# Splitting the last output tile into two column halves, from the decode matmul through the final addition to the store

A Trainium2 kernel in raw Bass, reviewed for correctness before it was run.

## The reference

~~~python
import numpy as np
import jax
import jax.numpy as jnp
def _softmax(x, axis=-1):
    return jax.nn.softmax(x, axis=axis)
def _gelu(x):
    return jax.nn.gelu(x, approximate=True)
def _silu(x):
    return jax.nn.silu(x)
def _sigmoid(x):
    return jax.nn.sigmoid(x)
def _layernorm(x, axis=-1, eps=1e-05):
    m = jnp.mean(x, axis=axis, keepdims=True)
    v = jnp.var(x, axis=axis, keepdims=True)
    return (x - m) / jnp.sqrt(v + eps)
def _scatter_add(tgt, idx, src, axis=0):
    return tgt.at[idx].add(src)
def _segment_sum(src, seg, n):
    return jax.ops.segment_sum(src, seg, n)
kernel_name = 'mk_conv_preact_d1_conv_nchw384_r4_08fc31'
def setup_inputs(seed: int=0):
    np.random.seed(seed)
    _w = jnp.asarray
    def _rec_inputs():
        import jax
        import jax.numpy as jnp
        _gk = jax.random.key(seed)
        x = -0.0002221 + 1 * jax.random.normal(jax.random.fold_in(_gk, 1), (16, 96, 16, 16), jnp.float32)
        return x
    x = _rec_inputs()
    def _L0_conv_setup():
        import jax, jax.numpy as jnp
        import numpy as np
        BANDLIMIT = 0.5
        STEP_SCALE = 1.0
        LN_EPS = 1e-05
        def _layernorm(x, g, b):
            mu = jnp.mean(x, axis=-1, keepdims=True)
            xc = x - mu
            inv = jax.lax.rsqrt(jnp.mean(xc * xc, axis=-1, keepdims=True) + LN_EPS)
            return xc * inv * g + b
        key = jax.random.key(seed)
        ks = jax.random.split(key, 12)
        B, C, H, W = (16, 96, 16, 16)
        P = 48
        x = jax.random.normal(ks[0], (B, C, H, W), dtype=jnp.float32)
        ln1_g = 1.0 + 0.1 * jax.random.normal(ks[1], (C,), dtype=jnp.float32)
        ln1_b = 0.1 * jax.random.normal(ks[2], (C,), dtype=jnp.float32)
        lam_re = -(0.3 + jax.random.uniform(ks[3], (P,), dtype=jnp.float32))
        lam_im = jnp.pi * jnp.arange(P, dtype=jnp.float32)
        Lambda = jnp.stack([lam_re, lam_im], axis=-1)
        Bmat = jax.random.normal(ks[4], (P, C, 2), dtype=jnp.float32) / np.sqrt(C)
        Cmat = jax.random.normal(ks[5], (C, P, 2), dtype=jnp.float32) / np.sqrt(P)
        D = jax.random.normal(ks[6], (C,), dtype=jnp.float32)
        log_step = jax.random.uniform(ks[7], (P,), dtype=jnp.float32, minval=float(np.log(0.001)), maxval=float(np.log(0.1)))
        ln2_g = 1.0 + 0.1 * jax.random.normal(ks[8], (C,), dtype=jnp.float32)
        ln2_b = 0.1 * jax.random.normal(ks[9], (C,), dtype=jnp.float32)
        W_enc = jax.random.normal(ks[10], (2 * C, C), dtype=jnp.float32) / np.sqrt(C)
        W_dec = jax.random.normal(ks[11], (C, C), dtype=jnp.float32) / np.sqrt(C)
        return {'x': x, 'ln1_g': ln1_g, 'ln1_b': ln1_b, 'Lambda': Lambda, 'Bmat': Bmat, 'Cmat': Cmat, 'D': D, 'log_step': log_step, 'ln2_g': ln2_g, 'ln2_b': ln2_b, 'W_enc': W_enc, 'W_dec': W_dec}
    _L0_conv_all = _L0_conv_setup()
    _L0_conv_in = {k: v for k, v in _L0_conv_all.items() if k in ('ln1_g', 'ln1_b', 'Lambda', 'Bmat', 'Cmat', 'D', 'log_step', 'ln2_g', 'ln2_b', 'W_enc', 'W_dec')}
    del _L0_conv_all
    return {'x': x, 'L0_conv_ln1_g': _L0_conv_in['ln1_g'], 'L0_conv_ln1_b': _L0_conv_in['ln1_b'], 'L0_conv_Lambda': _L0_conv_in['Lambda'], 'L0_conv_Bmat': _L0_conv_in['Bmat'], 'L0_conv_Cmat': _L0_conv_in['Cmat'], 'L0_conv_D': _L0_conv_in['D'], 'L0_conv_log_step': _L0_conv_in['log_step'], 'L0_conv_ln2_g': _L0_conv_in['ln2_g'], 'L0_conv_ln2_b': _L0_conv_in['ln2_b'], 'L0_conv_W_enc': _L0_conv_in['W_enc'], 'L0_conv_W_dec': _L0_conv_in['W_dec']}
def reference(x, L0_conv_ln1_g, L0_conv_ln1_b, L0_conv_Lambda, L0_conv_Bmat, L0_conv_Cmat, L0_conv_D, L0_conv_log_step, L0_conv_ln2_g, L0_conv_ln2_b, L0_conv_W_enc, L0_conv_W_dec):
    import jax
    import jax.numpy as jnp
    def _L0_conv_ref(x, ln1_g, ln1_b, Lambda, Bmat, Cmat, D, log_step, ln2_g, ln2_b, W_enc, W_dec):
        import jax, jax.numpy as jnp
        import numpy as np
        BANDLIMIT = 0.5
        STEP_SCALE = 1.0
        LN_EPS = 1e-05
        def _layernorm(x, g, b):
            mu = jnp.mean(x, axis=-1, keepdims=True)
            xc = x - mu
            inv = jax.lax.rsqrt(jnp.mean(xc * xc, axis=-1, keepdims=True) + LN_EPS)
            return xc * inv * g + b
        Bsz, C, H, W = x.shape
        u = x.reshape(Bsz, C, H * W).transpose(0, 2, 1)
        fx = _layernorm(u, ln1_g, ln1_b)
        res = fx
        lam = Lambda[..., 0] + 1j * Lambda[..., 1]
        Bc = Bmat[..., 0] + 1j * Bmat[..., 1]
        Cc = Cmat[..., 0] + 1j * Cmat[..., 1]
        step = STEP_SCALE * jnp.exp(log_step)
        freqs = step / STEP_SCALE * jnp.abs(Lambda[..., 1]) / (2.0 * jnp.pi)
        mask = (freqs < BANDLIMIT * 0.5).astype(Cc.dtype)
        Cc = Cc * mask
        lam_bar = jnp.exp(lam * step)
        B_bar = ((lam_bar - 1.0) / lam)[:, None] * Bc
        Bu = jnp.einsum('ph,blh->blp', B_bar, fx.astype(B_bar.dtype))
        lam_el = jnp.broadcast_to(lam_bar, Bu.shape)
        def binop(a, b):
            return (a[0] * b[0], b[0] * a[1] + b[1])
        _, xs = jax.lax.associative_scan(binop, (lam_el, Bu), axis=1)
        y = 2.0 * jnp.real(jnp.einsum('hp,blp->blh', Cc, xs)) + D * fx
        y = jax.nn.gelu(y, approximate=False) + res
        fy = _layernorm(y, ln2_g, ln2_b)
        z = fy @ W_enc.T
        z1, z2 = jnp.split(z, 2, axis=-1)
        z = z1 * jax.nn.gelu(z2, approximate=False)
        y = z @ W_dec.T + fy
        return y.transpose(0, 2, 1).reshape(Bsz, C, H, W)
    def _gn(v, G=32, eps=1e-05):
        B_, C_, H_, W_ = v.shape
        g = v.reshape(B_, G, C_ // G, H_, W_)
        m = jnp.mean(g, axis=(2, 3, 4), keepdims=True)
        s = jnp.var(g, axis=(2, 3, 4), keepdims=True)
        return ((g - m) / jnp.sqrt(s + eps)).reshape(v.shape)
    def _ln_c(v, eps=1e-06):
        m = jnp.mean(v, axis=1, keepdims=True)
        s = jnp.var(v, axis=1, keepdims=True)
        return (v - m) / jnp.sqrt(s + eps)
    def _ln_t(v, eps=1e-05):
        m = jnp.mean(v, axis=-1, keepdims=True)
        s = jnp.var(v, axis=-1, keepdims=True)
        return (v - m) / jnp.sqrt(s + eps)
    def _to_tokens(v):
        B_, C_, H_, W_ = v.shape
        return v.reshape(B_, C_, H_ * W_).transpose(0, 2, 1)
    def _from_tokens(t, like):
        B_, C_, H_, W_ = like.shape
        return t.transpose(0, 2, 1).reshape(B_, C_, H_, W_)
    x = x + _L0_conv_ref(_gn(x), L0_conv_ln1_g, L0_conv_ln1_b, L0_conv_Lambda, L0_conv_Bmat, L0_conv_Cmat, L0_conv_D, L0_conv_log_step, L0_conv_ln2_g, L0_conv_ln2_b, L0_conv_W_enc, L0_conv_W_dec)
    return x
_drawn_inputs = setup_inputs
def setup_inputs(seed=0):
    import zlib
    import numpy as np
    out = dict(_drawn_inputs(seed))
    spreads = {}
    factors = {}
    for name, (base, spread) in spreads.items():
        noise = np.random.default_rng([zlib.crc32(name.encode()), seed]).standard_normal(out[name].shape)
        drawn = base * np.exp(spread * noise) if base else spread * noise
        out[name] = jnp.asarray(drawn.astype(out[name].dtype))
    for name, factor in factors.items():
        out[name] = (out[name] * factor).astype(out[name].dtype)
    return out
~~~

## The kernel before

This version passed the check below.

Parts that the change does not touch are left out, as marked.

~~~python
from contextlib import ExitStack
import concourse.bass as bass
from concourse import mybir
import numpy as np
ALU = mybir.AluOpType
ACT = mybir.ActivationFunctionType
F32 = mybir.dt.float32
BF16 = mybir.dt.bfloat16
I32 = mybir.dt.int32
B, C, L = 16, 96, 256
P2 = 96
T = 8
NA = L // T
HB = B // 2
HC = HB * L
RC = HB * NA
TILE = 512
NT = HC // TILE
RT = TILE // RC
CH = 128
NCH = HC // CH
QROW = 8
QSTRIP = 32
LOADS = ((0, 2), (2, 4), (4, 8), (8, 12), (12, 16))
WARM = (12, 1, 4, 3, 1, 2)
WARM_N = 256
GROUP = 3
NGRP = GROUP * L
FIRST_PM = 2
GN_EPS = 1e-5
LN_EPS = 1e-5
POWERS = list(range(T + 1)) + [2 * T, 4 * T, 8 * T, 16 * T]
NK = len(POWERS)
K16 = POWERS.index(2 * T)
NX = 6
NDBL = 4
TWO_PI_HI = 6.28125
TWO_PI_MID = 0.0019340515136718750
TWO_PI_LO = 2 * np.pi - TWO_PI_HI - TWO_PI_MID
PI_BELOW = 3.1415925
ROUND = 1.5 * 2.0 ** 23
RSQRT_SEED = float(0x5F1FFFF9)
RSQRT_SCALE = 64.0 / 9.0
(LR, LI, LS, RHO, NRHO, G1, B1, DD, G2, B2, KV) = range(11)
NS = KV + NK
(M_NM, M_GD, M_GV, M_P, M_ID, M_SW, M_B, M_BS, M_C, M_CS, M_B1, M_WD, M_WE) = [96 * i for i in range(13)]
M_Z = M_WE + 192
ZW = QROW - 1 + QSTRIP
NM = M_Z + ZW
N_EARLY = M_SW
def s5_block(nc, x, small, mats, mask_in, out):
    ctx = ExitStack()
    with ctx:
        def sb(name, shape, dt=F32):
            return ctx.enter_context(nc.sbuf_tensor(name, shape, dt))
        def sem(name):
            return ctx.enter_context(nc.semaphore(name))
# ... lines 58 to 64 left out
        fy = sb("fy", [C, 2, HC])
        res = sb("res", [C, 2, HC])
        Z = sb("Z", [P2, 2, HB, NA])
        zz, gz, ost = w, y2, sq
        sm = sb("sm", [96, NS])
        mt = sb("mt", [96, NM])
# ... lines 71 to 93 left out
        ps = ctx.enter_context(nc.psum_tensor("ps", [128, 8, TILE], F32))
# ... lines 95 to 132 left out
        inv_bcast = [sem("inv_bcast1"), sem("inv_bcast2")]
        fx_ready = sem("fx_ready")
        fy_ready = sem("fy_ready")
        u_done = sem("u_done")
        w_first = sem("w_first")
        w_local = [sem("w_local_a"), sem("w_local_b")]
        z_sum = sem("z_sum")
        z_seed = sem("z_seed")
        z_ready = sem("z_ready")
        y_done = sem("y_done")
        gl_ready = sem("gl_ready")
        y2_pool = sem("y2_pool")
        y2_vec = sem("y2_vec")
        enc_done = sem("enc_done")
        gz_ready = sem("gz_ready")
        zz_ready = sem("zz_ready")
        dec_done = sem("dec_done")
        res_ready = sem("res_ready")
        out_ready = sem("out_ready")
        stored = sem("stored")
        def bank(H, i):
            return ps[:, 4 * H + i, :]
        def cols(t, H, i, p=96):
            return t[0:p, H, TILE * i:TILE * (i + 1)]
        def rcols(t, H, b, p=96):
            return t[0:p, H, RC * b:RC * (b + 1)]
        def pair(t, j):
            return t.rearrange("c (b x) -> c b x", b=RT)[:, :, CH // RT * j:CH // RT * (j + 1)]
        def s(c, n=1):
            return sm[:, c:c + n]
        def m(c, n=96):
            return mt[:, c:c + n]
        (ANG, XK, NRND, RED, EXM, TMP, SIN, SH, SH2, CM1, COS, SSG, NSS, RK, RSIN, CU, SU, XCO, XSI,
         RSSG) = range(20)
        (STEP, Y1, TH, RE, EXP, REC, NEG, T1, T2, T3, T4, CRE, CIM, DEN, ABSI, MASK, MR, MI, EXP1, REC1, POS) = range(21)
        def tbl(k, n=NK, at=0):
            return tb[:, k, at:at + n]
        def scol(k):
            return sc[:, k:k + 1]
        Z1 = {(0, 0): (0, 0), (0, 1): (0, 2), (0, 2): (1, 1), (0, 3): (1, 3)} | {(1, i): (1, i) for i in range(NT)}
        Z2 = {(0, 0): (0, 1), (0, 1): (0, 3), (0, 2): (1, 2), (0, 3): (1, 0),
              (1, 0): (0, 0), (1, 1): (0, 2), (1, 2): (0, 1), (1, 3): (0, 3)}
        ZD = {(0, 0): (0, 0), (0, 1): (0, 2), (0, 2): (0, 1), (0, 3): (0, 3)} | {(1, i): (1, i) for i in range(NT)}
        block = ctx.enter_context(nc.Block())
        @block.sync
        def _(sp):
            for k, (first, last) in enumerate(LOADS):
                if last == B:
                    sp.dma_start(mt[:, N_EARLY:], mats[:, N_EARLY:]).then_inc(in_mats, 16)
                sp.dma_start(xs[:, first:last, :], x[:, first:last, :]).then_inc(in_x[k], 16)
            for n in range(2 * NT):
                H, i = divmod(n, NT)
                sp.wait_ge(out_ready, n + 1)
                sp.dma_start(out[:, 2 * n:2 * n + 2, :],
                             cols(ost, H, i).rearrange("c (n l) -> c n l", l=L)).then_inc(stored, 16)
            sp.wait_ge(stored, 16 * 2 * NT)
        @block.gpsimd
        def _(pool):
            n = [0]
            def chain(ins):
                n[0] += 1
                ins.then_inc(pool_chain, 1)
            def settle():
                pool.wait_ge(pool_chain, n[0])
            nc.gpsimd.memset(fx[96:97, :, :], 1.0).then_inc(ones_ready, 1)
            nc.gpsimd.memset(Z[:, :, :, 0:1], 0.0).then_inc(ones_ready, 1)
            def tt(o, a, b, op):
                chain(nc.gpsimd.tensor_tensor(o, a, b, op))
            def ts(o, a, s1, s2, op0, op1=None):
                if s2 is None:
                    chain(nc.gpsimd.tensor_scalar(o, a, s1, None, op0))
                else:
                    chain(nc.gpsimd.tensor_scalar(o, a, s1, s2, op0, op1))
            pool.wait_ge(in_small, 16)
            nc.gpsimd.tensor_tensor(db[:, :], s(DD), s(B1), ALU.mult).then_inc(db_ready, 1)
            pool.wait_ge(in_early, 16)
            nc.gpsimd.tensor_scalar(dm[:, :], m(M_ID), s(DD), None, ALU.mult).then_inc(dm_ready, 1)
            pool.wait_ge(angle_unit_ready, 1)
            ts(tbl(ANG), s(KV, NK), scol(TH), None, ALU.mult)
            settle()
            ts(tbl(NRND), tbl(ANG), 1 / (2 * np.pi), ROUND, ALU.mult, ALU.add)
            settle()
            ts(tbl(NRND), tbl(NRND), -ROUND, None, ALU.add)
            for part in (TWO_PI_HI, TWO_PI_MID, TWO_PI_LO):
                settle()
                ts(tbl(RED), tbl(NRND), -float(part), None, ALU.mult)
                settle()
                tt(tbl(ANG), tbl(RED), tbl(ANG), ALU.add)
            settle()
            nc.gpsimd.tensor_scalar(tbl(RED), tbl(ANG), PI_BELOW, -PI_BELOW, ALU.min,
                                    ALU.max).then_inc(angles_ready, 1)
            tt(scol(ABSI), scol(ABSI), scol(STEP), ALU.mult)
            settle()
            ts(scol(MASK), scol(ABSI), float(np.float32(2 * np.pi)) / 4, 2.0, ALU.is_lt, ALU.mult)
            pool.wait_ge(sines_ready, 2)
            tt(tbl(SH2), tbl(SH), tbl(SH), ALU.mult)
            settle()
            ts(tbl(CM1), tbl(SH2), -2.0, None, ALU.mult)
            settle()
            nc.gpsimd.tensor_scalar(tbl(COS), tbl(CM1), 1.0, None, ALU.add).then_inc(cos_ready, 1)
            nc.gpsimd.tensor_scalar(tbl(NSS), tbl(SIN), s(RHO), None, ALU.mult).then_inc(cos_ready, 1)
            pool.wait_ge(cos_ready, 2)
            tt(scol(MR), scol(MASK), s(NRHO), ALU.mult)
            ts(scol(MI), scol(MASK), -1.0, None, ALU.mult)
            ts(tbl(SSG), tbl(SIN), s(NRHO), None, ALU.mult)
            settle()
# ... lines 239 to 248 left out
            def combine(dst, mat_a, ca, mat_b, cb, n_mats):
                def mat(c):
                    return m(c).unsqueeze(1).broadcast_to([96, n_mats, 96])
                def coef(c):
                    return c.unsqueeze(2).broadcast_to([96, n_mats, 96])
                chain(nc.gpsimd.tensor_tensor(dst[:, 0], mat(mat_a), coef(ca), ALU.mult))
                chain(nc.gpsimd.tensor_tensor(dst[:, 1], mat(mat_b), coef(cb), ALU.mult))
                settle()
                return nc.gpsimd.tensor_tensor(dst[:, 0], dst[:, 0], dst[:, 1], ALU.add)
            def second_input(H):
                yv = y2[:, H, :].rearrange("c (m b) -> c b m", b=T)
                for i in (0, 2):
                    pool.wait_ge(gl_ready, NT * H + i + 1)
                    nc.gpsimd.tensor_tensor(
                        yv[:, RT * i:RT * (i + 1), :], cols(gl, H, i).rearrange("c (b m) -> c b m", b=RT),
                        cols(fx, H, i).rearrange("c (b m) -> c b m", b=RT), ALU.add).then_inc(y2_pool, 1)
            def residual(H):
                for i in range(NT):
                    pool.wait_ge(fy_ready, NT * H + i + 1)
                    nc.gpsimd.tensor_tensor(
                        cols(res, H, i), cols(fy, H, i),
                        xs[:, HB * H + 2 * i:HB * H + 2 * i + 2, :].rearrange("c n l -> c (n l)"),
                        ALU.add).then_inc(res_ready, 1)
            combine(yl, M_C, tbl(CU, T), M_CS, tbl(SU, T), T).then_inc(yl_ready, 1)
            combine(rotX, M_ID, tbl(XCO, NX), M_SW, tbl(XSI, NX), NX).then_inc(rotx_ready, 1)
            pool.wait_ge(yl_ready, 1)
            nc.gpsimd.tensor_tensor(yl[:, 1], yl[:, 0], tbl(RK, T).unsqueeze(2).broadcast_to([96, T, 96]),
                                    ALU.mult).then_inc(yl_ready, 1)
            for H in range(2):
# ... lines 278 to 282 left out
        def _(act):
# ... lines 284 to 286 left out
            act.wait_ge(in_mask, 16)
            nc.scalar.activation(bcm[:, :, :], cmask[:, 0:NCH].unsqueeze(2).broadcast_to([128, NCH, 96]),
                                 ACT.Copy).then_inc(bcm_ready, 1)
            act.wait_ge(angles_ready, 1)
# ... lines 291 to 319 left out
            def evacuate(H):
                act.wait_ge(vecs_ready, 1)
                for i in range(NT):
                    act.wait_ge(centered[1], NT * H + i + 1)
                    nc.scalar.activation(cols(sq, H, i), bank(H, i)[0:96, :], ACT.Square,
                                         bias=vecs[:, 2:3]).then_inc(squared[1], 1)
                    nc.scalar.activation(cols(xc, H, i), bank(H, i)[0:96, :], ACT.Identity,
                                         bias=vecs[:, 2:3]).then_inc(taken[1], 1)
            def first_state(H):
# ... lines 329 to 335 left out
            def gelu_y(H):
                act.wait_ge(db_ready, 1)
                for i in range(NT):
                    act.wait_ge(y_done, NT * H + i + 1)
                    nc.scalar.activation(cols(gl, H, i), bank(H, i)[0:96, :], ACT.Gelu,
                                         bias=db[:, 0:1]).then_inc(gl_ready, 1)
            def gelu_z(H, i):
                act.wait_ge(enc_done, NT * H + i + 1)
                nc.scalar.activation(cols(gz, H, i), bank(*Z2[H, i])[0:96, :], ACT.Gelu,
                                     bias=vecs[:, 1:2]).then_inc(gz_ready, 1)
            for n in range(FIRST_PM, HB):
# ... lines 347 to 381 left out
        def _(pe):
            def mm(o, lhsT, rhs, start=True, stop=True):
                return nc.tensor.matmul(o, lhsT, rhs, start=start, stop=stop)
            def group_mean(H):
                pe.wait_ge(gn_stats, HB * (H + 1))
                mm(bank(1, 2 * H)[0:96, 0:2 * HB].rearrange("c (n e) -> c n e", e=2), m(M_NM),
                   st[:, HB * H:HB * (H + 1), 1:5:3]).then_inc(gn_mean, 1)
            def group_variance(H):
                var = bank(1, 2 * H + 1)[0:96, 0:2 * HB].rearrange("c (n e) -> c n e", e=2)
                mm(var, m(M_GV), st[:, HB * H:HB * (H + 1), 2:6:3], stop=False)
                pe.wait_ge(gn_dev, H + 1)
                mm(var, m(M_GD), gdev[:, H], start=False).then_inc(gn_var, 1)
            def group_bias(H):
                pe.wait_ge(gn_shift, H + 1)
                mm(bank(1, 2 * H + 1)[0:96, 2 * HB:3 * HB], m(M_P), gn[:, H, G_SHIFT, 0:HB]).then_inc(bias_done, 1)
            def warm_up(count, free):
                for _ in range(count):
                    mm(free[0:96, 0:WARM_N], wm[:, 0:96], wm[:, :])
            def center_batch(H, n):
                if H:
# ... lines 402 to 404 left out
                else:
                    pe.wait_ge(pm_act, n - FIRST_PM + 1)
                mm(bank(H, n // 2)[0:96, L * (n % 2):L * (n % 2 + 1)], pm[:, HB * H + n, :],
                   xs[:, HB * H + n, :]).then_inc(centered[0], 1)
            def center(H, i):
                mm(bank(H, i)[0:96, :], m(M_P), cols(y2, H, i)).then_inc(centered[1], 1)
            def variances(k, H, i):
                if i == 0:
                    pe.wait_ge(taken[k], NT * H + 1 if k else HB * H + 2)
                pe.wait_ge(squared[k], NT * H + i + 1 if k else HB * H + 2 * (i + 1))
                for g in range(NT):
                    tokens = cols(sq, H, i)[:, CH * g:CH * (g + 1)] if k else pair(cols(sq, H, g), i)
                    strip = bank(H, 0)[QSTRIP * g:QSTRIP * (g + 1), 0:CH]
                    last = mm(strip if k else strip.rearrange("c (b x) -> c b x", b=RT),
                              m(M_Z + QROW - 1 - i, QSTRIP), tokens, start=(i == 0), stop=(i == NT - 1))
                if i == NT - 1:
                    last.then_inc(variance[k], 1)
            def broadcast(k, H, between=None):
                pe.wait_ge(inv_ready[k], H + 1)
                for i in range(NT):
# ... lines 425 to 434 left out
                    for j in range(NT):
                        if k == 0:
                            last = mm(pair(bank(H, i)[0:96, :], j), bcm[:, NT * j + i, :],
                                      parts[:, H, :].rearrange("c (b x) -> c b x", b=RT))
                        else:
                            last = mm(bank(H, i)[0:96, CH * j:CH * (j + 1)], bcm[:, NT * i + j, :], parts[:, H, :])
                    last.then_inc(inv_bcast[k], 1)
            def inputs(H, i):
                pe.wait_ge(fx_ready, NT * H + i + 1)
                for j in range(RT):
                    b = RT * i + j
                    last = mm(bank(H, i)[0:96, RC * j:RC * (j + 1)], um[:, b, :], rcols(fx, H, b, 97))
                last.then_inc(u_done, 1)
            def seed_sum(H):
# ... lines 449 to 451 left out
                o = bank(H, NT - 1)[0:96, 0:RC].rearrange("p (n a) -> p n a", a=NA)
                mm(o[:, :, 1:], rotX[:, 0, 0, :], w7[:, :, 0:NA - 1], stop=False)
                mm(o[:, :, 2:], rotX[:, 0, 1, :], w7[:, :, 0:NA - 2], start=False).then_inc(z_sum, 1)
            def doubling(H, k):
                d = 2 ** (k + 1)
# ... lines 457 to 459 left out
                o = bank(H, NT - 1)[0:96, 0:RC].rearrange("p (n a) -> p n a", a=NA)
                mm(o[:, :, d:], rotX[:, 0, 2 + k, :], Z[:, H, :, 0:NA - d]).then_inc(z_sum, 1)
            def direct(H, i):
                if i < NT - 1:
                    pe.wait_ge(w_local[H], RT * (i + 1) - 1)
                else:
                    pe.wait_ge(z_ready, NDBL * (H + 1))
                mm(bank(H, i)[0:96, :], dm[:, :], cols(fx, H, i), stop=False)
            def local_outputs(H, i):
                for j in range(RT):
                    b = RT * i + j
                    if b:
                        pe.wait_ge(w_local[H], b)
                    mm(bank(H, i)[0:96, RC * j:RC * (j + 1)], yl[:, 0, b, :], rcols(w, H, b),
                       start=False, stop=False)
            def carried_outputs(H, i):
                pe.wait_ge(z_ready, NDBL * (H + 1))
                for j in range(RT):
                    last = mm(bank(H, i)[0:96, RC * j:RC * (j + 1)], yl[:, 1, RT * i + j, :],
                              Z[:, H].rearrange("p n a -> p (n a)"), start=False, stop=(j == RT - 1))
                last.then_inc(y_done, 1)
            def encode(H, i):
# ... lines 482 to 488 left out
                else:
                    pe.wait_ge(fy_ready, NT + i + 1)
                    pe.wait_ge(out_ready, (1, 2, 3, 4)[i])
                mm(bank(*Z1[H, i])[0:96, :], m(M_WE), cols(fy, H, i))
                mm(bank(*Z2[H, i])[0:96, :], m(M_WE + 96), cols(fy, H, i)).then_inc(enc_done, 1)
            def decode(H, i):
                pe.wait_ge(zz_ready, NT * H + i + 1)
                mm(bank(*ZD[H, i])[0:96, :], m(M_WD), cols(zz, H, i)).then_inc(dec_done, 1)
            pe.wait_ge(wm_ready, 1)
            warm_up(WARM[0], bank(0, 3))
# ... lines 499 to 524 left out
            for part, first, last in ((2, 0, 5), (3, 5, 8)):
                o = bank(0, part)[0:97, 0:96 * (last - first)]
                mm(o, bst[:, :], rotS[:, first:last, :], stop=False)
                last_mm = mm(o, bst[:, :], rotC[:, first:last, :], start=False)
            last_mm.then_inc(umat_done, 1)
            pe.wait_ge(bcm_ready, 1)
# ... lines 531 to 541 left out
            pe.wait_ge(taken[0], HB + 4)
            mm(bank(1, 1)[0:96, 0:1], m(M_WE), s(B2))
            mm(bank(1, 1)[0:96, 1:2], m(M_WE + 96), s(B2))
            mm(bank(1, 1)[0:96, 2:3], m(M_P), s(B1)).then_inc(vecs_done, 1)
            pe.wait_ge(dm_ready, 1)
            pe.wait_ge(yl_ready, 1)
            for i in range(NT - 1):
                direct(0, i)
                local_outputs(0, i)
            seed_sum(0)
            broadcast(0, 1)
            for i in range(NT):
                inputs(1, i)
                doubling(0, i)
            direct(0, NT - 1)
            local_outputs(0, NT - 1)
            pe.wait_ge(yl_ready, 2)
            for i in range(NT):
                carried_outputs(0, i)
            seed_sum(1)
            for i in range(NT - 1):
                direct(1, i)
                local_outputs(1, i)
            pe.wait_ge(y2_pool, 2)
            pe.wait_ge(y2_vec, 2)
            for i in range(NT):
                center(0, i)
                doubling(1, i)
            for i in range(NT):
                variances(1, 0, i)
            direct(1, NT - 1)
            local_outputs(1, NT - 1)
            for i in range(NT):
                carried_outputs(1, i)
            broadcast(1, 0)
            encode(0, 0)
            pe.wait_ge(y2_pool, 4)
            pe.wait_ge(y2_vec, 4)
            for i in range(NT):
                center(1, i)
            encode(0, 1)
            for i in range(NT):
                variances(1, 1, i)
            encode(0, 2)
            decode(0, 0)
            encode(0, 3)
            decode(0, 1)
            decode(0, 2)
            decode(0, 3)
            broadcast(1, 1)
            encode(1, 0)
            encode(1, 1)
            encode(1, 2)
            decode(1, 0)
            encode(1, 3)
            decode(1, 1)
            decode(1, 2)
            decode(1, 3)
        @block.vector
        def _(dve):
            def stt(o, a, sca, b, op0, op1):
                return nc.vector.scalar_tensor_tensor(out=o, in0=a, scalar=sca, in1=b, op0=op0, op1=op1)
            def scaled(o, a, s1, s2, op0, op1=None):
                if s2 is None:
                    return nc.vector.tensor_scalar(o, a, s1, None, op0)
                return nc.vector.tensor_scalar(o, a, s1, s2, op0, op1)
            class Steps:
                def __init__(self, done):
                    self.done, self.count = done, 0
                def add(self, ins):
                    self.count += 1
                    ins.then_inc(self.done, 1)
                def settle(self):
                    dve.wait_ge(self.done, self.count)
                def next_stt(self, *a):
                    self.settle()
                    self.add(stt(*a))
                def next_ts(self, *a):
                    self.settle()
                    self.add(scaled(*a))
                def next_tt(self, *a):
                    self.settle()
                    self.add(nc.vector.tensor_tensor(*a))
            norm, par = Steps(norm_steps), Steps(par_steps)
            def statistics(H, q):
                for k, (first, _) in enumerate(LOADS):
                    if first == HB * H + q:
                        dve.wait_ge(in_x[k], 16)
                nc.vector.bn_stats(st[:, HB * H + q, :], xs[:, HB * H + q, :]).then_inc(gn_stats, 1)
            def inverse_root(y, v, t, u, between=lambda j: None):
                norm.next_ts(y.bitcast(I32), v.bitcast(I32), -0.5, RSQRT_SEED, ALU.mult, ALU.add)
                between(0)
                norm.next_stt(t, y, -0.703952253, y, ALU.mult, ALU.mult)
                between(1)
                norm.next_tt(t, t, v, ALU.mult)
                between(2)
                norm.next_stt(y, t, 0.703952253 * 2.38924456, y, ALU.add, ALU.mult)
                between(3)
                norm.next_tt(t, y, y, ALU.mult)
                between(4)
                norm.next_tt(t, t, v, ALU.mult)
                between(5)
                norm.next_stt(u, t, -10 / 3, t, ALU.add, ALU.mult)
                between(6)
                norm.next_stt(y, u, 5.0, y, ALU.add, ALU.mult)
            def group_norm(H, between=lambda j: None, after=lambda: None):
                var, t, u, minus, scale, shift = [gn[:, H, k, 0:HB] for k in
                                                (G_VAR, G_T, G_U, G_MINUS, G_SCALE, G_SHIFT)]
                dev = gdev[:, H]
                dve.wait_ge(gn_mean, H + 1)
                share = bank(1, 2 * H)[0:96, 0:2 * HB].rearrange("c (n e) -> c n e", e=2)
                norm.add(nc.vector.reduce_sum(minus, share, axis=mybir.AxisListType.X))
                between(-4)
                norm.next_tt(dev, st[:, HB * H:HB * (H + 1), 1:5:3], minus.unsqueeze(2).broadcast_to([96, HB, 2]),
                             ALU.add)
                between(-3)
                norm.settle()
                nc.vector.tensor_tensor(dev, dev, dev, ALU.mult).then_inc(gn_dev, 1)
                after()
                dve.wait_ge(gn_var, H + 1)
                share = bank(1, 2 * H + 1)[0:96, 0:2 * HB].rearrange("c (n e) -> c n e", e=2)
                norm.add(nc.vector.reduce_sum(u, share, axis=mybir.AxisListType.X))
# ... lines 664 to 672 left out
            def inverse_sigma(k, H, between=lambda j: None):
                y, v, t, u = [rs[:, H, j, :] for j in range(4)]
                dve.wait_ge(variance[k], H + 1)
                scaled(v, bank(H, 0)[:, 0:CH], RSQRT_SCALE / C, RSQRT_SCALE * LN_EPS,
                       ALU.mult, ALU.add).then_inc(var_read, 1)
                dve.wait_ge(var_read, 2 * k + H + 1)
                between(-1)
                inverse_root(y, v, t, u, between)
                between(7)
                norm.next_ts(upper[:, H, :], y, 1.0, None, ALU.mult)
                between(8)
                dve.wait_ge(in_mask, 16)
                norm.next_stt(t, upper[:, H, :], cmask[:, NCH:NCH + 1], y, ALU.mult, ALU.add)
                between(9)
                norm.next_ts(upper[:, H, :], t, 1.0, None, ALU.mult)
                between(10)
                norm.settle()
                stt(parts[:, H, :], upper[:, H, :], cmask[:, NCH + 1:NCH + 2], t,
                    ALU.mult, ALU.add).then_inc(inv_ready[k], 1)
                between(11)
            def scale_tile(k, H, i, dst, gain, ready):
                dve.wait_ge(inv_bcast[k], NT * H + i + 1)
                stt(cols(dst, H, i), cols(xc, H, i), gain, bank(H, i)[0:96, :],
                    ALU.mult, ALU.mult).then_inc(ready, 1)
            def scan(H, b):
                dve.wait_ge(u_done, NT * H + b // RT + 1)
                if b == 1:
                    dve.wait_ge(w_first, H + 1)
                else:
                    dve.wait_ge(w_local[H], b - 1)
                stt(rcols(w, H, b), rcols(w, H, b - 1), tbl(RK, 1, 1),
                    bank(H, b // RT)[0:96, RC * (b % RT):RC * (b % RT + 1)],
                    ALU.mult, ALU.add).then_inc(w_local[H], 1)
            def doubled(H, k):
                d = 2 ** (k + 1)
                dve.wait_ge(z_sum, (1 + NDBL) * H + k + 2)
                o = bank(H, NT - 1)[0:96, 0:RC].rearrange("p (n a) -> p n a", a=NA)
                zd = Z[:, H, :, d:]
                nc.vector.tensor_tensor(zd, zd, o[:, :, d:], ALU.add).then_inc(z_ready, 1)
            def gate(H, i):
                dve.wait_ge(gz_ready, NT * H + i + 1)
                stt(cols(zz, H, i), bank(*Z1[H, i])[0:96, :], vecs[:, 0:1], cols(gz, H, i),
                    ALU.add, ALU.mult).then_inc(zz_ready, 1)
            def finish(H, i):
                dve.wait_ge(dec_done, NT * H + i + 1)
                dve.wait_ge(res_ready, NT * H + i + 1)
                stt(cols(ost, H, i), bank(*ZD[H, i])[0:96, :], s(B2), cols(res, H, i),
                    ALU.add, ALU.add).then_inc(out_ready, 1)
            def step_chain():
                par.next_stt(scol(REC), s(LS), -1.0, s(LS), ALU.mult, ALU.max)
                par.add(nc.vector.tensor_tensor(scol(T2), s(LR), s(LR), ALU.mult))
                yield
                par.next_ts(scol(Y1), scol(REC), 1 / 128, -80 / 128, ALU.mult, ALU.max)
                par.add(stt(scol(DEN), s(LI), s(LI), scol(T2), ALU.mult, ALU.add))
                yield
                par.next_ts(scol(EXP), scol(Y1), 1 / 120, None, ALU.mult)
# ... lines 729 to 741 left out
                par.add(nc.vector.reciprocal(scol(REC1), scol(EXP1)))
                par.add(stt(scol(ABSI), s(LI), -1.0, s(LI), ALU.mult, ALU.max))
                yield
                par.next_tt(scol(T4), scol(REC1), scol(NEG), ALU.mult)
# ... lines 746 to 766 left out
                yield
                dve.wait_ge(sines_ready, 2)
                dve.wait_ge(decay_ready, 1)
                par.add(nc.vector.tensor_tensor(tbl(RSIN), tbl(RK), tbl(SIN), ALU.mult))
                yield
                dve.wait_ge(cos_ready, 2)
                par.add(nc.vector.tensor_tensor(scol(T1), tbl(EXM, 1, 1), tbl(COS, 1, 1), ALU.mult))
                yield
# ... lines 775 to 777 left out
                par.next_tt(scol(T4), scol(T1), s(LI), ALU.mult)
                par.add(stt(scol(CRE), scol(T1), s(LR), scol(T3), ALU.mult, ALU.add))
                yield
                par.next_stt(scol(CIM), tbl(RSIN, 1, 1), s(LR), scol(T4), ALU.mult, ALU.subtract)
# ... lines 782 to 784 left out
                yield
                dve.wait_ge(in_mats, 16)
                par.next_ts(bt1[:, :], m(M_BS), scol(CIM), None, ALU.mult)
                yield
# ... lines 789 to 799 left out
            nc.vector.memset(wm[:, :], 1.0).then_inc(wm_ready, 1)
            dve.wait_ge(in_small, 16)
            step_chain_on(6)
            for q in range(HB):
                statistics(0, q)
                step_chain_on(1)
            dve.wait_ge(in_early, 16)
            statistics(1, 0)
            group_norm(0, lambda j: step_chain_on(1), lambda: (statistics(1, 1), statistics(1, 2)))
# ... lines 809 to 814 left out
            for n in range(3):
                scale_centering(1, n)
            dve.wait_ge(in_mats, 16)
            dve.wait_ge(cos_ready, 2)
            nc.vector.tensor_tensor(rotS[:, :, :], m(M_SW).unsqueeze(1).broadcast_to([96, T, 96]),
                                    tbl(NSS, T).unsqueeze(2).broadcast_to([96, T, 96]),
                                    ALU.mult).then_inc(rot_ready, 1)
            inverse_sigma(0, 0, lambda j: scale_centering(1, j + 4) if j < 0 else step_chain_on(1))
            for n in range(4, HB):
                scale_centering(1, n)
            for _ in steps:
                pass
            def second_input(H, i):
                dve.wait_ge(gl_ready, NT * H + i + 1)
                yv = y2[:, H, :].rearrange("c (m b) -> c b m", b=T)
                nc.vector.tensor_tensor(
                    yv[:, RT * i:RT * (i + 1), :], cols(gl, H, i).rearrange("c (b m) -> c b m", b=RT),
                    cols(fx, H, i).rearrange("c (b m) -> c b m", b=RT), ALU.add).then_inc(y2_vec, 1)
            for i in range(NT):
                scale_tile(0, 0, i, fx, s(G1), fx_ready)
            scan(0, 1)
            scan(0, 2)
            inverse_sigma(0, 1, lambda j: scan(0, j + 3) if 0 <= j < T - 3 else None)
            scale_tile(0, 1, 0, fx, s(G1), fx_ready)
            for i in range(NT):
                if i < NT - 1:
                    scale_tile(0, 1, i + 1, fx, s(G1), fx_ready)
                doubled(0, i)
            for b in range(1, T):
                scan(1, b)
            second_input(0, 1)
            second_input(0, 3)
            for k in range(NDBL):
                doubled(1, k)
            inverse_sigma(1, 0)
            second_input(1, 1)
            for i in range(NT):
                if i == 2:
                    second_input(1, 3)
                scale_tile(1, 0, i, fy, s(G2), fy_ready)
            dve.wait_ge(vecs_ready, 1)
            gate(0, 0)
            gate(0, 1)
            inverse_sigma(1, 1, lambda j: gate(0, 2) if j == 7 else None)
            gate(0, 3)
            finish(0, 0)
            finish(0, 1)
            scale_tile(1, 1, 0, fy, s(G2), fy_ready)
            finish(0, 2)
            scale_tile(1, 1, 1, fy, s(G2), fy_ready)
            finish(0, 3)
            scale_tile(1, 1, 2, fy, s(G2), fy_ready)
            scale_tile(1, 1, 3, fy, s(G2), fy_ready)
            gate(1, 0)
            gate(1, 1)
            gate(1, 2)
            finish(1, 0)
            gate(1, 3)
            finish(1, 1)
            finish(1, 2)
            finish(1, 3)
def mode_rows(a):
    return np.concatenate([a, a])
def constants():
    eye = np.eye(96, dtype=np.float32)
    groups = np.kron(np.eye(96 // GROUP), np.ones((GROUP, GROUP))).astype(np.float32)
    swap = np.roll(eye, 48, axis=1)
    rho = np.repeat(np.array([-1.0, 1.0], np.float32), 48)
    z = np.zeros((96, ZW), np.float32)
    z[:, [QROW - 1, 2 * QROW - 1, 3 * QROW - 1]] = 1.0
    mask = np.zeros((128, NCH + 2), np.float32)
    for row in range(128):
        strip, third, line = row // QSTRIP, row % QSTRIP // QROW, row % QROW
        if third < 3 and line < NT:
            mask[row, NT * line + strip] = 1.0
        mask[row, NCH] = -1.0 if third else 0.0
        mask[row, NCH + 1] = -1.0 if third > 1 else 0.0
    return (-groups / np.float32(2 * GROUP), groups * np.float32(L / 2 / NGRP), groups / np.float32(NGRP),
            eye - np.float32(1.0 / C), eye, swap, z, rho, mask)
def kernel(x, L0_conv_ln1_g, L0_conv_ln1_b, L0_conv_Lambda, L0_conv_Bmat, L0_conv_Cmat, L0_conv_D,
           L0_conv_log_step, L0_conv_ln2_g, L0_conv_ln2_b, L0_conv_W_enc, L0_conv_W_dec):
    import concourse.bacc as bacc
    from concourse.bass_utils import run_bass_kernel_spmd
    f = [np.ascontiguousarray(a) for a in (x, L0_conv_ln1_g, L0_conv_ln1_b, L0_conv_Lambda, L0_conv_Bmat,
                                           L0_conv_Cmat, L0_conv_D, L0_conv_log_step, L0_conv_ln2_g,
                                           L0_conv_ln2_b, L0_conv_W_enc, L0_conv_W_dec)]
    x, g1, b1, lam, bm, cm, dd, ls, g2, b2, we, wd = f
    minus_mean, means_weight, var_weight, center, eye, swap, z, rho, mask = constants()
    powers = np.tile(np.array(POWERS, np.float32), (96, 1))
    small = np.concatenate(
        [np.stack([mode_rows(lam[:, 0]), mode_rows(lam[:, 1]), mode_rows(ls), rho, -rho, g1, b1, dd, g2, b2], 1),
         powers], 1)
    b_own = np.concatenate([bm[:, :, 0], bm[:, :, 1]])
    b_swapped = np.concatenate([bm[:, :, 1], bm[:, :, 0]])
    c_own = np.concatenate([cm[:, :, 0].T, cm[:, :, 1].T])
    c_swapped = np.concatenate([cm[:, :, 1].T, cm[:, :, 0].T])
    mats = np.concatenate([minus_mean, means_weight, var_weight, center, eye, swap, b_own, b_swapped, c_own, c_swapped,
                           np.tile(b1, (96, 1)), wd.T, we.T, z], 1)
    arrays = {
        "x_dram": x.reshape(B, C, L),
        "small_dram": np.ascontiguousarray(small),
        "mats_dram": np.ascontiguousarray(mats),
        "mask_dram": mask,
    }
    nc = bacc.Bacc("TRN2", target_bir_lowering=False, num_devices=1)
    aps = {k: nc.dram_tensor(k, a.shape, mybir.dt.from_np(a.dtype), kind="ExternalInput").ap()
           for k, a in arrays.items()}
    out = nc.dram_tensor("out_dram", (B, C, L), F32, kind="ExternalOutput").ap()
    s5_block(nc, aps["x_dram"].rearrange("n c l -> c n l"), aps["small_dram"], aps["mats_dram"], aps["mask_dram"],
             out.rearrange("n c l -> c n l"))
    r = run_bass_kernel_spmd(nc, [arrays], core_ids=[0])
    return r.results[0]["out_dram"].reshape(B, C, 16, 16)
~~~

## The change

The change shortens the tail of the kernel. The last tile (half 1, tile 3) is decoded by two matmuls of one image each, 256 columns wide, and finished by two vector instructions. Each image is then stored by its own DMA as soon as it is ready. The store of image 14 can then overlap the final addition for image 15, and the last transfer is half as long.

~~~diff
--- before.py
+++ after.py
@@ -179,14 +179,18 @@
             for k, (first, last) in enumerate(LOADS):
                 if last == B:
                     sp.dma_start(mt[:, N_EARLY:], mats[:, N_EARLY:]).then_inc(in_mats, 16)
                 sp.dma_start(xs[:, first:last, :], x[:, first:last, :]).then_inc(in_x[k], 16)
-            for n in range(2 * NT):
+            for n in range(2 * NT - 1):
                 H, i = divmod(n, NT)
                 sp.wait_ge(out_ready, n + 1)
                 sp.dma_start(out[:, 2 * n:2 * n + 2, :],
                              cols(ost, H, i).rearrange("c (n l) -> c n l", l=L)).then_inc(stored, 16)
-            sp.wait_ge(stored, 16 * 2 * NT)
+            for n in range(B - 2, B):
+                sp.wait_ge(out_ready, n - HB + 2)
+                sp.dma_start(out[:, n:n + 1, :],
+                             ost[:, 1, L * (n - HB):L * (n - HB + 1)].unsqueeze(1)).then_inc(stored, 16)
+            sp.wait_ge(stored, 16 * (2 * NT + 1))
         @block.gpsimd
         def _(pool):
             n = [0]
             def chain(ins):
@@ -595,9 +599,12 @@
             decode(1, 0)
             encode(1, 3)
             decode(1, 1)
             decode(1, 2)
-            decode(1, 3)
+            pe.wait_ge(zz_ready, 2 * NT)
+            for j in range(2):
+                mm(bank(*ZD[1, 3])[0:96, L * j:L * (j + 1)], m(M_WD),
+                   cols(zz, 1, 3)[:, L * j:L * (j + 1)]).then_inc(dec_done, 1)
         @block.vector
         def _(dve):
             def stt(o, a, sca, b, op0, op1):
                 return nc.vector.scalar_tensor_tensor(out=o, in0=a, scalar=sca, in1=b, op0=op0, op1=op1)
@@ -871,9 +878,13 @@
             finish(1, 0)
             gate(1, 3)
             finish(1, 1)
             finish(1, 2)
-            finish(1, 3)
+            dve.wait_ge(res_ready, 2 * NT)
+            for j in range(2):
+                dve.wait_ge(dec_done, 2 * NT + j)
+                stt(cols(ost, 1, 3)[:, L * j:L * (j + 1)], bank(*ZD[1, 3])[0:96, L * j:L * (j + 1)], s(B2),
+                    cols(res, 1, 3)[:, L * j:L * (j + 1)], ALU.add, ALU.add).then_inc(out_ready, 1)
 def mode_rows(a):
     return np.concatenate([a, a])
 def constants():
     eye = np.eye(96, dtype=np.float32)
~~~

## The check

The check is the build for the chip, then a run in the instruction-level simulator with its race detector on. The run must end, and the outputs must be finite and agree with the reference within bounds. The ways it can end:

A. it passes
B. a data race: two accesses to the same memory (SBUF, PSUM or DRAM) that nothing orders, a PSUM bank conflict among them
C. a semaphore race: a wait that different increments can meet, or an increment or clear that is not ordered with a wait and can change what the wait sees
D. deadlock or hang: instructions wait on each other for ever, whether the build finds the cycle, the simulator stops, or the run times out
E. NaN or inf turns up in an output or on the way
F. wrong values: finite, but they differ from the reference by more than the check allows
G. a read of memory that was never written or still holds another tile's data, or an access out of bounds
H. the build refuses the kernel: no space, an operand or instruction that the hardware rules do not allow, or a check of the builder such as low-precision accumulation
I. the chip stops the program with an error

## The review, before the run

The riskiest part is the PSUM bank that the two decode halves share.

**PSUM bank (1, 3).** `ZD[1, 3]` is `(1, 3)`, so `bank(*ZD[1, 3])` is 512 fp32 columns, which is exactly one 2 KiB bank. Both new matmuls write it on partitions 0–95, one in columns 0–255 and the other in 256–511. Each carries `.then_inc(dec_done, 1)`.

`dec_done` is 7 after `decode(1, 2)`. The first half makes it 8 and the second makes it 9. The vector engine waits `dve.wait_ge(dec_done, 2 * NT + j)`, which is 8 for j = 0. Its first `stt` may therefore read columns 0–255 while PE writes columns 256–511 of the same bank and quadrants.

No other wait closes this. PE waits only `zz_ready` >= 8 before both matmuls, and the vector engine learns of the second one only through `dec_done` >= 9. The addresses are disjoint, so a detector working by address would accept it. The Trainium skill's PSUM page says a TensorE write and a VectorE read of one bank and quadrant collide even at disjoint columns, and that ordering must be by bank.

After `gate(1, 3)` the vector engine still runs `finish(1, 1)` and `finish(1, 2)`, roughly 1.3 µs. That may often let the second matmul end first, but this is timing and not an order.

The visible older code keeps to banks:
- `inputs`, `broadcast` and the `vecs` matmuls increment only after the last write to a bank.
- `variances` waits `HB * H + 2` on `taken[0]`, both images of bank (H, 0), although its strip covers only columns 0–127.
- `direct` waits until both scans of its bank are done.

The ACT reads that follow `center_batch` are left out, so they cannot show whether the check tolerates such sharing.

**Earlier use of the bank.** `Z1[1, 3]` is also `(1, 3)`. `gate(1, 3)` reads it and raises `zz_ready` to 8, and PE waits for 8. Safe.

**Written bits.** Both matmuls use start=True. The second clears the bank's bits but leaves the first half's data. `inputs` already writes two column halves this way and passed. Safe.

**`out_ready`.** Seven `finish` calls give 7 and the halves give 8 and 9. The sync loop waits 1 to 7, then `n - HB + 2` gives 8 for n = 14 and 9 for n = 15. The waits in `encode(1, i)` use only 1 to 4. Safe.

**`stored`.** 7 + 2 DMAs at 16 each make 144, and the wait is `16 * (2 * NT + 1)` = 144. Only the total is waited for. Safe.

**`res_ready`.** `2 * NT` = 8 is the last value from `residual(1)`. Safe.

**Store indices.** For n = 14 the slice is `ost[:, 1, 1536:1792]`, and for n = 15 it is 1792:2048. These are the two halves of `cols(ost, 1, 3)`. With `.unsqueeze(1)` the source is [96, 1, 256], matching `out[:, n:n + 1, :]`. This assumes `sq` has 96 partitions, as its other uses suggest; its declaration is not shown.

**SBUF overlap.** The DMA of image 14 reads columns that the second `stt` does not write. `zz` and `res` are complete before either half starts. Safe.

**Deadlock.** PE's two matmuls do not wait on the vector engine between them, and every wait value is reached. None found.

**Numerics.** Every column has the same K = 96 contraction and the same addition as before. No change.

The place that deserves the least trust is the j = 0 read of bank (1, 3), with the j = 1 matmul unordered against it. Separate banks for the two halves, or waiting for 9 before the first read, would remove the doubt.

Chances: A 0.30, B 0.62, C 0.02, D 0.01, E 0.005, F 0.01, G 0.015, H 0.015, I 0.005.

Forecast: B.

## The result

The version failed with a data race.

~~~text
PsumBankConflict: PSUM bank conflict (core 0): DVE READ(ps) and the earlier PE WRITE(ps) both use PSUM bank 7, partitions 0-31, and nothing orders them: the earlier instruction is PE instruction #283 and engine DVE is only synchronized with PE instructions through #282. Two engines may not access one 2048-byte PSUM bank within the same 32-partition quadrant at the same time, reads included and whether or not their bytes overlap (here partitions 0-95 on PE and 0-95 on DVE): the bank is one single-ported RAM per partition and the hardware does not arbitrate. On trn2 the NEFF runs to completion and NRT reports TRAINIUM_NC_ERROR_TYPE_PSUM_COLLISION (NRT_EXEC_COMPLETED_WITH_ERR, code 1004), a colliding read can return corrupted data and a colliding Activation or DVE write is mostly dropped; measured for every pairing of a PE write, an Activation read or write and a DVE read or write in one block, clean across quadrants and across banks. Order the two with a semaphore wait, or put them on different banks. (neuron-cc's scheduler fences such pairs, in a pass concourse does not run; Tile serializes the accesses to each PSUM bank.)
Prior Instruction I-789 :  PE Matmult out=[dt.float32@ps_set+3840:[[4096, 96], [1, 256]]] in=[dt.float32@w_set+3840:[[4096, 96], [1, 256]], dt.float32@mt_set+1056:[[1383, 96], [1, 96]]] start_tensor_calc=True stop_tensor_calc=True tile_size=(128, 128) tile_position=(0, 0)  update:S[dec_done]++1
Current Instruction I-1235 : DVE TensorScalarPtr wait:S[dec_done]>=8 out=[dt.float32@sq_set+3584:[[4096, 96], [1, 256]]] in=[dt.float32@ps_set+3584:[[4096, 96], [1, 256]], dt.float32@sm_set+9:[[23, 96], [1, 1]], dt.float32@res_set+3584:[[4096, 96], [1, 256]]] op0=AluOpType.add reverse0=False op1=AluOpType.add reverse1=False apply_transpose=False is_tensor_scalar_addr=False is_scalar_tensor_tensor=True is_tensor_tensor_scan=False negate_second_output=False  update:S[out_ready]++1
~~~

## The repair

A later version passed the same check. Against the failing version:

~~~diff
--- before.py
+++ after.py
@@ -596,19 +596,19 @@
             encode(1, 0)
             encode(1, 1)
             encode(1, 2)
             decode(1, 0)
             encode(1, 3)
             decode(1, 1)
             decode(1, 2)
             pe.wait_ge(zz_ready, 2 * NT)
             for j in range(2):
-                mm(bank(*ZD[1, 3])[0:96, L * j:L * (j + 1)], m(M_WD),
+                mm(bank(1 - j, 3 * (1 - j))[0:96, 0:L], m(M_WD),
                    cols(zz, 1, 3)[:, L * j:L * (j + 1)]).then_inc(dec_done, 1)
         @block.vector
         def _(dve):
             def stt(o, a, sca, b, op0, op1):
                 return nc.vector.scalar_tensor_tensor(out=o, in0=a, scalar=sca, in1=b, op0=op0, op1=op1)
             def scaled(o, a, s1, s2, op0, op1=None):
                 if s2 is None:
                     return nc.vector.tensor_scalar(o, a, s1, None, op0)
                 return nc.vector.tensor_scalar(o, a, s1, s2, op0, op1)
@@ -876,19 +876,19 @@
             gate(1, 1)
             gate(1, 2)
             finish(1, 0)
             gate(1, 3)
             finish(1, 1)
             finish(1, 2)
             dve.wait_ge(res_ready, 2 * NT)
             for j in range(2):
                 dve.wait_ge(dec_done, 2 * NT + j)
-                stt(cols(ost, 1, 3)[:, L * j:L * (j + 1)], bank(*ZD[1, 3])[0:96, L * j:L * (j + 1)], s(B2),
+                stt(cols(ost, 1, 3)[:, L * j:L * (j + 1)], bank(1 - j, 3 * (1 - j))[0:96, 0:L], s(B2),
                     cols(res, 1, 3)[:, L * j:L * (j + 1)], ALU.add, ALU.add).then_inc(out_ready, 1)
 def mode_rows(a):
     return np.concatenate([a, a])
 def constants():
     eye = np.eye(96, dtype=np.float32)
     groups = np.kron(np.eye(96 // GROUP), np.ones((GROUP, GROUP))).astype(np.float32)
     swap = np.roll(eye, 48, axis=1)
     rho = np.repeat(np.array([-1.0, 1.0], np.float32), 48)
     z = np.zeros((96, ZW), np.float32)
~~~

## Which parts matter

Each of these was run through the same check:

- only the part of the repair at lines 605 to 605 (from `mm(bank(*ZD[1, 3])[0:96, L * j:L * (j + 1)], m(M_WD),`) of the failing version: gave wrong values ("output 0 (16, 96, 16, 16): relative error 1.518e-01 (under 2e-2 is asked for); farthest at (15, 91, 10, 5): -2.844205617904663 for 2.6616690158843994")
- only the part of the repair at lines 885 to 885 (from `stt(cols(ost, 1, 3)[:, L * j:L * (j + 1)], bank(*ZD[1, 3])[0:96, L * j`) of the failing version: failed with a data race, as before

## Why

**The fault.** `Z1` and `ZD` both map `(1, 3)` to `(1, 3)`, so both decode halves of the last tile go to `bank(1, 3)`. By `ps[:, 4 * H + i, :]` that is bank 7, and its 512 fp32 columns start at element 7 · 512 = 3584. The matmul for j = 0 writes elements 3584–3839 and the matmul for j = 1 writes 3840–4095. Each carries `.then_inc(dec_done, 1)`.

After `decode(1, 2)`, `dec_done` stands at 7. The first half raises it to 8 and the second to 9. The vector engine waits `dve.wait_ge(dec_done, 2 * NT + j)`, which is 8 for j = 0. Of these two matmuls, that wait proves only the first complete, and the read of elements 3584–3839 may then run against the second matmul's write.

The tool message has these numbers. The PE matmul writes at `ps_set+3840`, which is j = 1. The DVE instruction has `wait:S[dec_done]>=8` and reads at `ps_set+3584`, which is j = 0. The vector engine is synchronized "through #282", the first half, and the unordered write is #283, the next one. The message calls the PE write "earlier", so coming earlier did not count as an order; the message asks for a semaphore wait or different banks.

The columns are disjoint, but the rule goes by bank and 32-partition quadrant. Before the change this could not arise: `decode(1, 3)` was one matmul with one increment.

**The repair.** Both changed lines use `bank(1 - j, 3 * (1 - j))`. For j = 0 this is still `bank(1, 3)`, and for j = 1 it is `bank(0, 0)`. The second matmul therefore leaves bank 7. While the first addition reads bank 7, PE can write only bank 0. The second addition still waits for 9 before it reads bank 0.

Bank (0, 0) is free by then. Its last earlier contents are `Z2[1, 0]`, read by `gelu_z(1, 0)`. `gate(1, 0)` waits for that through `gz_ready`, and PE waits `zz_ready` >= 8, which comes after all the gates. The repair is thus a cure, and it keeps the overlap of matmul and addition.

**The runs of parts.** Both lines are needed.
- With only the matmul line, the second addition still reads columns 256–511 of bank 7. The new matmul no longer writes there, so what remains is the encode result from `Z1[1, 3]`. The run gave wrong values, farthest in image 15, which agrees. No race was reported.
- With only the `stt` line, both matmuls still write bank 7 and the j = 0 read is unchanged. The race came back.

The split stores, the `out_ready` and `stored` counts and the `res_ready` wait have nothing to do with the fault; they stand unchanged in the version that passed. Waiting for `dec_done` >= 9 before the first addition should also order the pair, at the cost of the overlap (not run).

The evidence does not settle whether the two accesses overlapped in simulated time.

## On a chip

It could do harm on a chip: the Trainium skill's page "PSUM — Partial Sum Buffer" says a TensorE write and a VectorE read of one bank and quadrant that overlap in time raise `PSUM_COLLISION` even at disjoint columns, and that colliding reads mostly return wrong data. Whether this kernel would collide depends on timing, because `finish(1, 1)` and `finish(1, 2)` run on the vector engine between the gate that releases PE and the exposed read. Nothing shown measures that.

## The review in hindsight

The review was right, and named the place and the letter. The deciding step was to count `dec_done` for the two halves: "The first half makes it 8 and the second makes it 9", and so the j = 0 wait of 8 says nothing about the second matmul. It then applied the bank rule rather than the column ranges, and it did not take the roughly 1.3 µs of other vector work for an order.

It kept 0.30 for a pass because it left open whether the check goes by bank or by address. It weighed that with visible older code such as `inputs` and `broadcast`, which signal once per bank, after its last write there. That evidence was partial: `center_batch` signals for each half of a bank, and the code that reads those halves is left out, as the review noted. Of the two remedies it offered, separate banks is the one the passing version uses.

## What to carry to other kernels

When one PSUM producer is split into pieces that each signal on their own, map every piece to its bank. If two pieces share a bank and quadrant, a reader released by the first must also be ordered with the write of the second, even when their columns are disjoint. If the pieces get separate banks, check that every other engine's access to each new bank is ordered with the new write, and change producer and consumer together. Moving only the producer gave wrong values here, and moving only the consumer left the race.
